# A change to a kernel

A Trainium2 kernel in raw Bass. Each change is traced through the code before it is run; then its result is given, and at the end why.

## The inputs

From the reference program:

~~~python
kernel_name = 'mk_perceiver_d2_seqx_r8_e969d4'
~~~

The reference program's inputs, by name, type and shape:

~~~text
x: float32 [16, 64, 256]
ctx_512: float32 [16, 128, 64]
L0_xattn_Wq: float32 [2048, 256]
L0_xattn_w_kc_q: float32 [16, 128, 192]
L0_xattn_w_kc_kv: float32 [16, 128, 64]
L0_xattn_W_qr: float32 [16, 192, 64]
L0_xattn_W_kr: float32 [16, 64, 64]
L0_xattn_Wo: float32 [256, 2048]
L0_attn_Wq: float32 [256, 256]
L0_attn_Wk: float32 [256, 256]
L0_attn_Wv: float32 [256, 256]
L0_attn_Wo: float32 [256, 256]
L0_ffn_SU_ug: float32 [256]
L0_ffn_SU_dp: float32 [1024]
L0_ffn_Wscale_ug: float32 [2048]
L0_ffn_Wscale_dp: float32 [256]
L0_ffn_W_up: float32 [1024, 256]
L0_ffn_W_gate: float32 [1024, 256]
L0_ffn_W_down: float32 [256, 1024]
L1_xattn_Wq: float32 [256, 256]
L1_xattn_Wkv_expand: float32 [512, 64]
L1_xattn_Wout: float32 [256, 256]
L1_attn_W_qkv: float32 [8192, 256]
L1_attn_W_z: float32 [4096, 256]
L1_attn_W_a: float32 [32, 256]
L1_attn_W_b: float32 [32, 256]
L1_attn_conv_w: float32 [8192, 4]
L1_attn_A_log: float32 [32]
L1_attn_dt_bias: float32 [32]
L1_attn_norm_w: float32 [128]
L1_attn_W_out: float32 [256, 4096]
L1_ffn_gate_w: float32 [32, 256]
L1_ffn_Wg: float32 [32, 96, 256]
L1_ffn_Wu: float32 [32, 96, 256]
L1_ffn_Wd: float32 [32, 256, 96]
~~~

## The kernel

This version passes the check below. Parts that the changes do not touch are left out, as marked.

~~~python
import numpy as np
import concourse.bass as bass
from concourse import mybir
from contextlib import ExitStack
F32 = mybir.dt.float32
ALU = mybir.AluOpType
ACT = mybir.ActivationFunctionType
AX = mybir.AxisListType
P = 128
B, S, D = 16, 64, 256
TILES = B * S // P
DC = D // P
L, DCTX = 128, 64
H0, K0, CQ, R0 = 16, 128, 192, 64
HQ = CQ // 2
NH, HD = 16, 16
PAIRS = NH // 2
INTER = 1024
IC = INTER // P
HK, HV, DK = 16, 32, 128
NE, TOPK, EI = 32, 8, 96
MC = NE * EI // P
MB = NE * EI // 512
LEVELS = 6
BIG = 1e30
def shape_constants():
# ... lines 27 to 54 left out
    sq, cq = rope(S, CQ)
    put("cosq", np.concatenate([cq[:, :HQ].T, cq[:, HQ:].T], axis=1))
    put("sinq", np.concatenate([sq[:, :HQ].T, sq[:, HQ:].T], axis=1))
    sk, ck = rope(L, DCTX)
    sk = sk * np.where(np.arange(DCTX) < DCTX // 2, -1.0, 1.0)
    put("cosk", ck)
    put("sink", sk)
# ... lines 62 to 70 stand in the diff
            return ctx.enter_context(nc.sbuf_tensor(name, shape, F32))
        def semaphores(ctx, names, phase=""):
            made = {n: nc.alloc_semaphore(phase + n) for n in names.split()}
            def retire():
                nc.clear_and_free_semaphores(list(made.values()))
                nc.all_engine_barrier()
            ctx.callback(retire)
            return made
        X = sb(root, "X", [P, TILES, D])
        con = sb(root, "con", [P, CONSTS.shape[1]])
        HT = sb(root, "HT", [P, DC, B * S])
        bn = sb(root, "bn", [P, 2, 6])
        mv = sb(root, "mv", [P, 2, 2])
        ve = sb(root, "ve", [P, 2, 1])
        rstd = sb(root, "rstd", [P, 2, 1])
        hn = sb(root, "hn", [P, 2, D])
        carrier = sb(root, "carrier", [P, 1])
        PS = root.enter_context(nc.psum_tensor("PS", [P, 8, 512], F32))
        def C(name, rows=P):
            o, n = CONST_AT[name]
            return con[0:rows, o:o + n]
        def over(ap, n):
            return ap.unsqueeze(1).broadcast_to([ap.shape[0], n, ap.shape[1]])
        def each(ap, n):
            return ap.unsqueeze(2).broadcast_to([ap.shape[0], ap.shape[1], n])
        def norm_stats(v, i, p, stats, n):
            v.bn_stats(bn[:, p, :], X[:, bass.ds(i * 2 + p, 1), :]).then_inc(stats, 1)
            v.wait_ge(stats, n * 4 + 1)
            v.memset(carrier[:, :], 0.0)
            v.bn_aggr(mv[:, p, :], bn[:, p, :]).then_inc(stats, 1)
            v.wait_ge(stats, n * 4 + 2)
            v.tensor_scalar(ve[:, p, :], mv[:, p, 1:2], 1e-5, None, ALU.add).then_inc(stats, 1)
        def norm_root(g, n, p, stats, rooted):
            g.wait_ge(stats, n * 4 + 3)
            g.tensor_tensor(rstd[:, p, :], ve[:, p, :], C("mhalf")[:, 0:1], ALU.pow).then_inc(rooted, 1)
        def norm_apply(v, i, p, stats, rooted, turned, n):
# ... lines 107 to 110 left out
        def norm_turn(pe, n, p, bank, stats, turned):
# ... lines 112 to 115 left out
        def hT_psum(bank):
            return PS[:, bank, 0:D].rearrange("p (c n) -> p c n", c=DC)
        mid = root.enter_context(ExitStack())
        kvr = sb(mid, "kvr", [P, B, DCTX])
        kvT = sb(mid, "kvT", [DCTX, B, L])
        cxT = sb(mid, "cxT", [DCTX, B, L])
        TTd = nc.dram_tensor("queries_scratch", (DCTX, B, H0, S), F32, kind="Internal").ap()
        W2 = sb(mid, "W2", [P, H0 // 2, D])
        with ExitStack() as ctx:
# ... lines 125 to 127 left out
            s = semaphores(ctx, "p0_in p0_x p0_kv p0_dve p0_stats0 p0_stats1 p0_root0 p0_root1 p0_turned0 p0_turned1 p0_hT0 p0_hT1")
            with nc.Block() as block:
                @block.sync
                def _(sp):
                    sp.dma_start(con[:, :], d["consts"]).then_inc(s["p0_x"], 16)
                    sp.dma_start(X[:, :, :], d["x"].rearrange("(n b) s c -> (b s) n c", b=2)).then_inc(s["p0_x"], 16)
                    sp.dma_start(cxT[:, :, :], d["ctxT"]).then_inc(s["p0_in"], 16)
# ... lines 135 to 138 left out
                def _(v):
# ... lines 140 to 146 left out
                    v.tensor_tensor(kvT[:, :, :], cxT[:, :, :], over(C("coskT", DCTX), B), ALU.mult).then_inc(s["p0_dve"], 1)
                    v.tensor_tensor(cxr[:, :, :], cxr[:, :, :], over(C("sinkT", DCTX), B), ALU.mult).then_inc(s["p0_dve"], 1)
                    v.tensor_tensor(kvr[:, :, :], cx[:, :, :], over(C("cosk"), B), ALU.mult).then_inc(s["p0_dve"], 1)
                    v.tensor_tensor(cr[:, :, :], cr[:, :, :], over(C("sink"), B), ALU.mult).then_inc(s["p0_dve"], 1)
                    v.wait_ge(s["p0_dve"], 2)
                    v.tensor_tensor(kvT[:, :, :], kvT[:, :, :], cxr[:, :, :], ALU.add).then_inc(s["p0_kv"], 1)
                    v.wait_ge(s["p0_dve"], 4)
                    v.tensor_tensor(kvr[:, :, :], kvr[:, :, :], cr[:, :, :], ALU.add).then_inc(s["p0_kv"], 1)
# ... lines 155 to 161 left out
                def _(pe):
                    for p in range(2):
                        pe.sem_inc(s[f"p0_turned{p}"], 1)
                    with pe.Fori(0, TILES // 2) as i:
                        for p in range(2):
                            pe.wait_ge(s[f"p0_hT{p}"], i + 1)
                            norm_turn(pe, i, p, p, s[f"p0_stats{p}"], s[f"p0_turned{p}"])
                @block.scalar
                def _(a):
                    for p in range(2):
                        a.sem_inc(s[f"p0_hT{p}"], 1)
                    with a.Fori(0, TILES // 2) as i:
# ... lines 174 to 183 stand in the diff
            cw = sb(ctx, "cw", [P, 2, DC, CQ])
            mw = sb(ctx, "mw", [HQ, 2, 2, DCTX])
            ra = sb(ctx, "ra", [HQ, 2, 512])
            rb = sb(ctx, "rb", [HQ, 2, 512])
            rc = sb(ctx, "rc", [HQ, 2, 512])
# ... lines 189 to 195 stand in the diff
                    def load(h, p):
                        sp.dma_start(wk[:, p, :], d["l0x_k"][bass.ds(h, 1), :, :].rearrange("a p n -> (a p) n")).then_inc(s[f"p1_w{p}"], 16)
                        sp.dma_start(wr[:, p, :], d["l0x_r"][bass.ds(h, 1), :, :].rearrange("a p n -> (a p) n")).then_inc(s[f"p1_w{p}"], 16)
# ... lines 199 to 204 stand in the diff
                            sp.dma_start(TTd[:, f * 8:(f + 1) * 8, bass.ds(h, 1), :].rearrange("p b a s -> p b (a s)"), tts[:, f, :].rearrange("p (b s) -> p b s", s=S)).then_inc(s[f"p1_st{f}"], 16)
                    with sp.Fori(0, H0 // 2 - 1) as i:
                        for p in range(2):
                            sp.wait_ge(s["p1_w2"], i * 2 + p + 1)
                            load(i * 2 + p + 2, p)
                            store(i * 2 + p)
                    for h in (H0 - 2, H0 - 1):
# ... lines 212 to 266 stand in the diff
                        return over(C(name, HQ)[:, c * S:(c + 1) * S], 512 // S)
                    def view(ap):
                        return ap.rearrange("p (b s) -> p b s", s=S)
                    with v.Fori(0, H0 // 2) as i:
                        for p in range(2):
                            h = i * 2 + p
                            for f in range(2):
                                prod, rope = s[f"p1_prod{f}"], s[f"p1_rope{f}"]
                                q0, q1 = view(PS[0:HQ, 2 + 2 * f, :]), view(PS[0:HQ, 3 + 2 * f, :])
                                v.wait_ge(s[f"p1_q{f}"], h + 1)
                                v.wait_ge(s[f"p1_t{f}"], h + 1)
# ... lines 278 to 280 left out
                                v.tensor_tensor(view(rd[:, f, :]), q0, table("sinq", 1), ALU.mult).then_inc(prod, 1)
                                v.wait_ge(prod, h * 4 + 2)
# ... lines 283 to 296 stand in the diff
                @block.sync
# ... lines 298 to 318 stand in the diff
        ctd = sb(ctx, "ctd", [DCTX, 2, 2, 2, S])
        hTd = sb(ctx, "hTd", [P, 2, DC, 2, 2, S])
        b1 = sb(ctx, "b1", [P, 2, 2048])
        b2 = sb(ctx, "b2", [P, 2, 2048])
        b3 = sb(ctx, "b3", [P, 2, 2048])
        hT = sb(ctx, "hT", [P, 2, DC, P])
        qT = sb(ctx, "qT", [P, 2, DC, P])
        oT = sb(ctx, "oT", [P, 2, DC, P])
# ... lines 327 to 333 stand in the diff
            return bass.ds(i * 2 + p, 1)
        def queries(p):
            return b1[0:DCTX, p, :].rearrange("p (b g n) -> p b g n", b=2, n=P)
        def probs0(p):
            return b2[:, p, :].rearrange("p (g l) -> p g l", l=L)
        def probsT0(p, b):
            return b1[:, p, b * 1024:(b + 1) * 1024].rearrange("p (g h s) -> p g h s", h=2, s=S)
        def ctxT(p):
            return b3[:, p, 0:1024].rearrange("p (g n) -> p g n", n=P)
        def keys(p, c, b):
            o = (c * 2 + b) * 512
            return b1[:, p, o:o + 512]
        def probs(p):
            return b2[:, p, 0:1024].rearrange("p (h s) -> p h s", s=S)
        def probsT(p):
            return b3[:, p, 0:1024].rearrange("p (g n) -> p g n", n=P)
        def banks(p, a, n):
            return PS[:, 4 * p + a:4 * p + a + n, :].rearrange("p k n -> p (k n)")
# ... lines 352 to 366 stand in the diff
                    sp.dma_start(kr[:, p, :, :], kvr[:, bass.ds(t * 2, 2), :]).then_inc(s[f"tt{p}"], 16)
# ... lines 368 to 374 stand in the diff
                    for p in range(2):
                        sp.wait_ge(s[f"aout{p}"], i * 2 + 2)
# ... lines 377 to 388 stand in the diff
                def turn(i, q, p):
                    norm_turn(pe, i * 4 + q, p, 4 * p, s[f"stats{p}"], s[f"turned{p}"])
                def attention(i, a, p):
                    n = i * 2 + a
                    wq, wo = (aw[:, :, 0:D], aw[:, :, 3 * D:4 * D]) if a == 0 else (xw[:, :, 0:D], xw[:, :, D:2 * D])
# ... lines 394 to 456 left out
                with pe.Fori(0, TURNS) as i:
# ... lines 458 to 491 left out
                    for p in range(2):
                        pe.wait_ge(s[f"fx{p}"], i + 1)
                        for c in range(DC):
                            pe.matmul(PS[:, 4 * p + 1, c * P:(c + 1) * P], C("had"), hT[:, p, 0, :], start=True, stop=False)
# ... lines 496 to 501 stand in the diff
                            for k in range(DC):
                                mm = pe.matmul(PS[:, 4 * p + m // 4, (m % 4) * P:(m % 4 + 1) * P], ug[:, k, m * P:(m + 1) * P],
                                               qT[:, p, k, :], start=(k == 0), stop=(k == DC - 1))
                        mm.then_inc(s[f"ug{p}"], 1)
                    for p in range(2):
                        pe.wait_ge(s[f"fy{p}"], i * 2 + 2)
                        for m in range(IC):
                            mm = pe.matmul(PS[:, 4 * p, 0:D], b3[:, p, m * P:(m + 1) * P], dn[:, m, :],
                                           start=(m == 0), stop=(m == IC - 1))
# ... lines 511 to 513 left out
                    narrow(i, 1)
                    for p in range(2):
                        turn(i, 3, p)
# ... lines 517 to 523 stand in the diff
                    n = i * 4 + q
                    a.wait_ge(s[f"turned{p}"], n + 2)
                    if q == 1:
                        for c in range(DC):
                            x = a.activation(hT[:, p, c, :], PS[:, 4 * p, c * P:(c + 1) * P], ACT.Copy, scale=su[:, c:c + 1])
                        x.then_inc(s[f"fx{p}"], 1)
                    elif q == 3:
                        a.activation(HT[:, :, bass.ds(i * 2 * P + p * P, P)], hT_psum(4 * p), ACT.Copy).then_inc(s[f"hT{p}"], 1)
                    else:
# ... lines 533 to 536 left out
                        a.activation(hT[:, p, :, :], hT_psum(4 * p), ACT.Copy).then_inc(s[f"hT{p}"], 1)
                def narrow(i, k):
                    n = i * 2 + k
                    for p in range(2):
                        a.wait_ge(s[f"qkv{p}"], n + 1)
                        a.activation(qT[:, p, :, :], PS[:, 4 * p + 2, 0:D].rearrange("p (c n) -> p c n", c=DC), ACT.Copy).then_inc(s[f"q{p}"], 1)
                        for h in range(2):
                            r = slice(64 * h, 64 * h + S)
                            a.activation(vb[r, p, :, h, :], PS[r, 4 * p + 1, :].rearrange("p (g h d) -> p g h d", h=2, d=HD)[:, :, h, :],
                                         ACT.Copy).then_inc(s[f"vv{p}"], 1)
# ... lines 547 to 549 left out
                    for p in range(2):
                        a.wait_ge(s[f"atp{p}"], n + 1)
                        a.activation(b3[:, p, 0:1024], banks(p, 0, 2), ACT.Copy).then_inc(s[f"apt{p}"], 1)
                    for p in range(2):
                        a.wait_ge(s[f"av{p}"], n + 1)
                        a.activation(oT[:, p, :, :], PS[:, 4 * p + 2, 0:D].rearrange("p (c n) -> p c n", c=DC), ACT.Copy).then_inc(s[f"ot{p}"], 1)
                with a.Fori(0, TURNS) as i:
# ... lines 557 to 559 left out
                    for p in range(2):
                        for b in range(2):
                            a.wait_ge(s[f"tp{p}"], i * 2 + b + 1)
                            a.activation(b1[:, p, b * 1024:(b + 1) * 1024], banks(p, 2 * b, 2), ACT.Copy).then_inc(s[f"pt{p}"], 1)
                    for p in range(2):
                        for b in range(2):
                            a.wait_ge(s[f"cx{p}"], i * 2 + b + 1)
                            a.activation(ctxT(p)[:, :, b * S:(b + 1) * S], PS[:, 4 * p + 2 * b, :].rearrange("p (g s) -> p g s", s=S),
                                         ACT.Copy).then_inc(s[f"ct{p}"], 1)
# ... lines 569 to 577 left out
                    for p in range(2):
                        a.wait_ge(s[f"ug{p}"], i + 1)
                        a.activation(b2[:, p, 0:1024], banks(p, 2, 2), ACT.Tanh, scale=0.5).then_inc(s[f"th{p}"], 1)
                    for p in range(2):
                        copy_hT(i, 2, p)
                    narrow(i, 1)
                    for p in range(2):
                        copy_hT(i, 3, p)
# ... lines 586 to 591 stand in the diff
                            norm_root(g, i * 4 + q, p, s[f"stats{p}"], s[f"root{p}"])
            @block.vector
# ... lines 594 to 601 stand in the diff
                        v.wait_ge(prep, k)
# ... lines 603 to 616 stand in the diff
                    v.reciprocal(rs[:, p, :], rs[:, p, :]).then_inc(sem, 1)
                    v.wait_ge(sem, n * 3 + 2)
                    v.tensor_tensor(x, x, each(rs[:, p, :], x.shape[2]), ALU.mult).then_inc(sem, 1)
                def residual(i, p, bank, ready, n, done):
                    v.wait_ge(ready, n)
                    v.tensor_tensor(X[:, tile(i, p), :], X[:, tile(i, p), :], PS[:, bank, 0:D].unsqueeze(1), ALU.add).then_inc(done, 1)
# ... lines 623 to 629 left out
                def narrow(i, a):
                    n = i * 2 + a
                    for p in range(2):
                        v.wait_ge(s[f"qkv{p}"], n + 1)
                        for c in range(DC):
                            for b in range(2):
                                o = D + c * P + b * S
                                v.tensor_tensor(keys(p, c, b).rearrange("p (h s) -> p h s", s=S),
                                                over(PS[:, 4 * p, o:o + S], 8), each(C("head"), S), ALU.mult).then_inc(s[f"kb{p}"], 1)
                    for p in range(2):
# ... lines 640 to 645 left out
                        v.tensor_reduce(mx[:, p, :], x, AX.X, ALU.max).then_inc(sem, 1)
                        v.wait_ge(sem, n * 3 + 2)
                        v.tensor_tensor(x, x, each(mx[:, p, :], S), ALU.subtract).then_inc(sem, 1)
# ... lines 649 to 653 left out
                with v.Fori(0, TURNS) as i:
                    for p in range(2):
                        v.wait_ge(s[f"sc{p}"], i + 1)
                        x, sem = banks(p, 0, 4).rearrange("p (g l) -> p g l", l=L), s[f"sm{p}"]
                        v.tensor_reduce(mx[:, p, :], x, AX.X, ALU.max).then_inc(sem, 1)
                        v.wait_ge(sem, i * 2 + 1)
                        v.tensor_tensor(probs0(p), x, each(mx[:, p, :], L), ALU.subtract).then_inc(sem, 1)
# ... lines 661 to 668 left out
                    for p in range(2):
                        v.wait_ge(s[f"th{p}"], i + 1)
                        v.scalar_tensor_tensor(b3[:, p, 0:1024], b2[:, p, 0:1024], 1.0, banks(p, 2, 2), ALU.add, ALU.mult).then_inc(s[f"fy{p}"], 1)
                        v.wait_ge(s[f"fy{p}"], i * 2 + 1)
                        v.tensor_tensor(b3[:, p, 0:1024], b3[:, p, 0:1024], banks(p, 0, 2), ALU.mult).then_inc(s[f"fy{p}"], 1)
# ... lines 674 to 678 left out
def phase3(nc, d, sb, semaphores, C, over, each, X, HT, PS, carrier):
    TK = B * S
    with ExitStack() as ctx:
        ga = sb(ctx, "ga", [P, TILES, 2 * HV])
        with ExitStack() as c2:
# ... lines 684 to 688 left out
            s = semaphores(c2, "ab_in ab_mm ab_v ab_a")
            av, bv = ab[:, :, 0:HV], ab[:, :, HV:2 * HV]
            ea, eb = e[:, :, 0:HV], e[:, :, HV:2 * HV]
            with nc.Block() as block:
                @block.sync
                def _(sp):
                    sp.dma_start(wab[:, :, :], d["gdn_ab"]).then_inc(s["ab_in"], 16)
                    sp.dma_start(al[:, :], d["gdn_al"].partition_broadcast(P)).then_inc(s["ab_in"], 16)
# ... lines 697 to 706 left out
                def _(v):
                    ps = PS[:, 0, :].rearrange("p (n h) -> p n h", n=TILES)
                    v.wait_ge(s["ab_mm"], 1)
                    v.tensor_tensor(av, ps[:, :, 0:HV], over(dtb[:, :], TILES), ALU.add).then_inc(s["ab_v"], 1)
# ... lines 711 to 763 left out
        s = semaphores(ctx, "win zin cin oin nin zz zt z2 pj tap conv th y sq ss kk gj gm dps e et ed nm rr rq av pd vt vc vs at ats "
# ... lines 765 to 773 left out
        def twice(ap):
            return ap.unsqueeze(2).broadcast_to([P, TILES, 2, S])
        def blocks(ap, b):
            return ap[64 * b:64 * b + S, :, 64 * b:64 * b + S]
        def bank(k):
# ... lines 779 to 785 stand in the diff
                def head(j):
                    return d["gdn_w"][bass.ds(j, 1), :, :].rearrange("a p n -> (a p) n")
# ... lines 788 to 1003 left out
            def _(a):
# ... lines 1005 to 1025 left out
                def split(dst, hv, b0, done):
                    for b in range(2):
                        a.activation(blocks(dst[:, hv, :, :], b),
                                     blocks(wide(b0).rearrange("p (n t) -> p n t", t=P), b), ACT.Copy).then_inc(done, 1)
# ... lines 1030 to 1164 left out
            def _(v):
# ... lines 1166 to 1200 left out
                def chain(j, beside):
# ... lines 1202 to 1206 left out
                    for k in range(1, LEVELS):
                        for hv in range(2):
                            v.wait_ge(s["x"], j * 10 + (k - 1) * 2 + hv + 1)
                            v.tensor_tensor(Xs[:, hv, :, :], bank(4 + hv), over(C(f"lvl{k}"), TILES), ALU.mult).then_inc(s["xs"], 1)
# ... lines 1211 to 1226 left out
                    for hv in range(2):
                        v.wait_ge(s["us"], j * 2 + hv + 1)
                        v.tensor_reduce(ms[:, hv, :], sq[:, hv, :].rearrange("p (n c) -> p n c", c=DK), AX.X, ALU.add).then_inc(s["ms"], 1)
# ... lines 1230 to 1237 left out
                    v.tensor_tensor(dl[:, 0, :, :], dl[:, 0, :, :], each(ms[:, 0, :], DK), ALU.mult).then_inc(s["og0"], 1)
# ... lines 1239 to 1262 left out
def phase4(nc, d, sb, semaphores, C, over, each, X, PS, carrier, norm_stats, norm_root, norm_apply, norm_turn, hT_psum):
    W = NE * EI
    with ExitStack() as ctx:
        wr = sb(ctx, "w_router", [P, DC, NE])
        wg = sb(ctx, "wg", [P, DC, W])
        wu = sb(ctx, "wu", [P, DC, W])
# ... lines 1269 to 1274 left out
        lm = sb(ctx, "lm", [P, 2, 1])
        top = sb(ctx, "top", [P, 2, TOPK])
        rep = sb(ctx, "rep", [P, 2, NE])
        rw = sb(ctx, "rw", [P, 2, NE])
        names = "stats root turned hT lgt le rt gu th y ht aT dn res"
        s = semaphores(ctx, "wsm wup wdn " + " ".join(f"{n}{p}" for n in names.split() for p in range(2)), "p4_")
        with nc.Block() as block:
# ... lines 1282 to 1289 stand in the diff
                for p in range(2):
                    pe.sem_inc(s[f"turned{p}"], 1)
                pe.wait_ge(s["wsm"], 16)
                with pe.Fori(0, TILES // 2) as i:
                    for p in range(2):
                        pe.wait_ge(s[f"res{p}"], i + 1)
                        norm_turn(pe, i, p, 4 * p, s[f"stats{p}"], s[f"turned{p}"])
                    for p in range(2):
                        pe.wait_ge(s[f"hT{p}"], i + 1)
# ... lines 1299 to 1308 stand in the diff
                                    mm = pe.matmul(PS[:, 4 * p + 2 * (m % 2) + o, :], hT[:, p, k, :], w[:, k, m * 512:(m + 1) * 512],
                                                   start=(k == 0), stop=(k == DC - 1))
                            mm.then_inc(s[f"gu{p}"], 1)
                    pe.wait_ge(s["wdn"], 16)
                    for p in range(2):
                        pe.wait_ge(s[f"y{p}"], (i + 1) * (2 * MB + 1) + 4)
                        for m in range(MB + 1):
                            if m < MB:
                                pe.wait_ge(s[f"aT{p}"], i * MB + m + 1)
# ... lines 1318 to 1321 left out
                            if m > 0:
                                pe.wait_ge(s[f"aT{p}"], i * MB + m + 2)
# ... lines 1324 to 1327 left out
                        mm.then_inc(s[f"dn{p}"], 1)
            @block.scalar
            def _(a):
                for p in range(2):
                    a.sem_inc(s[f"aT{p}"], 2)
                with a.Fori(0, TILES // 2) as i:
                    for p in range(2):
                        a.wait_ge(s[f"turned{p}"], i + 2)
                        a.activation(hT[:, p, :, :], hT_psum(4 * p), ACT.Copy).then_inc(s[f"hT{p}"], 1)
# ... lines 1337 to 1339 left out
                    for p in range(2):
                        for m in range(MB):
                            a.wait_ge(s[f"gu{p}"], i * MB + m + 1)
                            a.activation(th[:, p, m % 2, :], PS[:, 4 * p + 2 * (m % 2), :], ACT.Tanh, scale=0.5).then_inc(s[f"th{p}"], 1)
                    for p in range(2):
                        for m in range(MB):
                            a.wait_ge(s[f"ht{p}"], i * MB + m + 1)
                            a.activation(acT[:, p, m * 512:(m + 1) * 512], PS[:, 4 * p + m % 2, :], ACT.Copy).then_inc(s[f"aT{p}"], 1)
# ... lines 1348 to 1353 left out
            def _(v):
# ... lines 1355 to 1357 left out
                with v.Fori(0, TILES // 2) as i:
# ... lines 1359 to 1362 left out
                    for p in range(2):
                        rt = s[f"rt{p}"]
                        v.wait_ge(s[f"lgt{p}"], i + 1)
                        v.tensor_reduce(lm[:, p, :], PS[:, 4 * p + 3, 0:NE], AX.X, ALU.max).then_inc(rt, 1)
                        v.wait_ge(rt, i * 6 + 1)
                        v.tensor_scalar(lg[:, p, :], PS[:, 4 * p + 3, 0:NE], lm[:, p, :], None, ALU.subtract).then_inc(rt, 1)
                    for p in range(2):
# ... lines 1370 to 1376 left out
                        v.tensor_reduce(lm[:, p, :], top[:, p, :], AX.X, ALU.add).then_inc(rt, 1)
# ... lines 1378 to 1383 left out
                    for p in range(2):
                        yy = s[f"y{p}"]
                        y0 = i * (2 * MB + 1) + 4
                        for m in range(MB):
                            out = act[:, p, m * 512:(m + 1) * 512]
                            v.wait_ge(s[f"th{p}"], i * MB + m + 1)
# ... lines 1390 to 1392 left out
                        v.wait_ge(yy, y0 + 2 * MB)
                        x = act[:, p, :].rearrange("p (e i) -> p e i", i=EI)
                        v.tensor_tensor(x, x, each(rw[:, p, :], EI), ALU.mult).then_inc(yy, 1)
                    for p in range(2):
                        v.wait_ge(s[f"dn{p}"], i + 1)
                        t = bass.ds(i * 2 + p, 1)
                        v.tensor_tensor(X[:, t, :], X[:, t, :], PS[:, 4 * p + 2, 0:D].unsqueeze(1), ALU.add).then_inc(s[f"res{p}"], 1)
def layouts(i):
# ... lines 1401 to 1404 left out
    ctx = g["ctx_512"]
# ... lines 1406 to 1424 left out
    cw = g["L1_attn_conv_w"].reshape(-1, P, 4)
    wo = chunks(T(g["L1_attn_W_out"].T))
    packs = []
    for j in range(HK):
        blocks = (HK + j, j, 2 * HK + 2 * j, 2 * HK + 2 * j + 1)
        packs.append(np.concatenate(
            [np.concatenate([wqkv[:, :, b * P:(b + 1) * P] for b in blocks], axis=2).reshape(P, -1),
             wz[:, :, j * 2 * DK:(j + 1) * 2 * DK].reshape(P, -1),
             wo[:, 2 * j:2 * j + 2, :].reshape(P, -1)] + [cw[b] for b in blocks], axis=1))
# ... lines 1434 to 1437 left out
    n["moe_gate"] = chunks(T(g["L1_ffn_gate_w"].T))
    n["moe_g"] = chunks(T(g["L1_ffn_Wg"].reshape(-1, D).T))
# ... lines 1440 to 1446 stand in the diff
    nc = _bacc.Bacc("TRN2", target_bir_lowering=False, num_devices=1)
    arrays, args = {}, {}
    for name, a in layouts(inputs).items():
# ... lines 1450 to 1455 stand in the diff
~~~

## The check

Each version is built for the chip and then run in the instruction-level simulator with its race detector on. The run must end, and the outputs must be finite and agree with the reference within bounds. A version can fail by a data race, a semaphore race, a deadlock, NaN or inf, wrong values, a read of memory that it has not written, or a refusal by the build. The simulator fills memory that was never written with NaN and refuses most reads of bytes that still belong to an earlier tile.

## Change 1, to the kernel above

~~~diff
--- before.py
+++ after.py
@@ -62,9 +62,8 @@
     put("coskT", ck.T)
     put("sinkT", sk.T)
     return np.concatenate(cols, axis=1), at
-HEADS_RUN = HK
 CONSTS, CONST_AT = shape_constants()
-def build(nc, d, out, phases=5):
+def build(nc, d, out):
     root = ExitStack()
     with root:
         def sb(ctx, name, shape):
@@ -174,10 +173,13 @@
                         for p in range(2):
                             a.wait_ge(s[f"p0_turned{p}"], i + 2)
                             a.activation(HT[:, :, bass.ds(i * 2 * P + p * P, P)], hT_psum(p), ACT.Copy).then_inc(s[f"p0_hT{p}"], 1)
+        weights = (aw, xw, xkv, ug, dn, wsu, wsd, su, sud) = tuple(
+            sb(mid, name, shape) for name, shape in
+            (("aw", [P, DC, 4 * D]), ("xw", [P, DC, 2 * D]), ("xkv", [DCTX, 2 * D]), ("ug", [P, DC, 2 * INTER]), ("dn", [P, IC, D]),
+             ("wsu", [P, 2 * INTER]), ("wsd", [P, D]), ("su", [P, DC]), ("sud", [P, IC])))
         KW = D + CQ + DCTX + D
         RW = CQ + DCTX
-        if phases >= 1:
-          with ExitStack() as ctx:
+        with ExitStack() as ctx:
             wk = sb(ctx, "wk", [P, 2, KW])
             tts = sb(ctx, "tts", [DCTX, 2, 512])
             wr = sb(ctx, "wr", [R0, 2, RW])
@@ -189,7 +191,7 @@
             rd = sb(ctx, "rd", [HQ, 2, 512])
             r0 = sb(ctx, "r0", [HQ, 2, 512])
             r1 = sb(ctx, "r1", [HQ, 2, 512])
-            s = semaphores(ctx, "p1_w0 p1_w1 p1_c p1_mw p1_w2 p1_cs p1_ms p1_w2s p1_q0 p1_q1 p1_prod0 p1_prod1 p1_rope0 p1_rope1 p1_t0 p1_t1 p1_ts0 p1_ts1 p1_st0 p1_st1")
+            s = semaphores(ctx, "p1_w0 p1_w1 p1_c p1_mw p1_w2 p1_cs p1_ms p1_w2s p1_q0 p1_q1 p1_prod0 p1_prod1 p1_rope0 p1_rope1 p1_t0 p1_t1 p1_ts0 p1_ts1 p1_st0 p1_st1 p1_next")
             with nc.Block() as block:
                 @block.sync
                 def _(sp):
@@ -199,6 +201,15 @@
                     for p in range(2):
                         load(p, p)
                         sp.sem_inc(s[f"p1_st{p}"], 16)
+                    sp.dma_start(dn[:, :, :], d["ffn_dn"]).then_inc(s["p1_next"], 16)
+                    sp.dma_start(wsu[:, :], d["ffn_ws"].partition_broadcast(P)).then_inc(s["p1_next"], 16)
+                    sp.dma_start(ug[:, :, :], d["ffn_ug"]).then_inc(s["p1_next"], 16)
+                    sp.dma_start(wsd[:, :], d["ffn_wsd"].partition_broadcast(P)).then_inc(s["p1_next"], 16)
+                    sp.dma_start(su[:, :], d["ffn_su"]).then_inc(s["p1_next"], 16)
+                    sp.dma_start(sud[:, :], d["ffn_sud"]).then_inc(s["p1_next"], 16)
+                    sp.dma_start(aw[:, :, :], d["attn_w"]).then_inc(s["p1_next"], 16)
+                    sp.dma_start(xw[:, :, :], d["xattn_w"]).then_inc(s["p1_next"], 16)
+                    sp.dma_start(xkv[:, :], d["xattn_kv"]).then_inc(s["p1_next"], 16)
                     def store(h):
                         for f in range(2):
                             sp.wait_ge(s[f"p1_ts{f}"], h + 2)
@@ -212,55 +223,73 @@
                         store(h)
                     for f in range(2):
                         sp.wait_ge(s[f"p1_st{f}"], H0 * 16 + 16)
+                    sp.wait_ge(s["p1_next"], 9 * 16)
                 @block.tensor
                 def _(pe):
                     for f in range(2):
                         pe.sem_inc(s[f"p1_t{f}"], 1)
-                    with pe.Fori(0, H0 // 2) as i:
+                    def fold(i, p):
+                        pe.wait_ge(s[f"p1_w{p}"], i * 32 + 32)
+                        pe.wait_ge(s["p1_w2s"], i * 2 + p + 1)
+                        for c in range(DC):
+                            mm = pe.matmul(PS[:, 0, c * CQ:(c + 1) * CQ], wk[:, p, c * P:(c + 1) * P],
+                                           wk[:, p, D:D + CQ], start=True, stop=True)
+                        mm.then_inc(s["p1_c"], 1)
+                        for c in range(2):
+                            mm = pe.matmul(PS[0:HQ, 1, c * DCTX:(c + 1) * DCTX], wr[:, p, c * HQ:(c + 1) * HQ],
+                                           wr[:, p, CQ:RW], start=True, stop=True)
+                        mm.then_inc(s["p1_mw"], 1)
+                        pe.matmul(PS[64 * p:64 * p + DCTX, 1, P:P + D], wk[:, p, D + CQ:D + CQ + DCTX],
+                                  wk[:, p, D + CQ + DCTX:KW], start=True, stop=True).then_inc(s["p1_w2"], 1)
+                    def queries(i, p, last):
+                        h = i * 2 + p
+                        pe.wait_ge(s["p1_cs"], h + 1)
+                        for f in range(2):
+                            for c in range(2):
+                                for k in range(DC):
+                                    mm = pe.matmul(PS[0:HQ, 2 + 2 * f + c, :], cw[:, p, k, c * HQ:(c + 1) * HQ],
+                                                   HT[:, k, f * 512:(f + 1) * 512], start=(k == 0), stop=(k == DC - 1))
+                            mm.then_inc(s[f"p1_q{f}"], 1)
+                        pe.wait_ge(s["p1_ms"], h + 1)
+                        for f in range(2):
+                            pe.wait_ge(s[f"p1_rope{f}"], h * 2 + 2)
+                            pe.wait_ge(s[f"p1_ts{f}"], h + 1)
+                            pe.matmul(PS[0:DCTX, 6 + f, :], mw[:, p, 0, :], r0[:, f, :], start=True, stop=False)
+                            pe.matmul(PS[0:DCTX, 6 + f, :], mw[:, p, 1, :], r1[:, f, :], start=False, stop=True).then_inc(s[f"p1_t{f}"], 1)
+                            if f == 0 and not last:
+                                fold(i + p, 1 - p)
+                    fold(0, 0)
+                    with pe.Fori(0, H0 // 2 - 1) as i:
                         for p in range(2):
-                            h = i * 2 + p
-                            pe.wait_ge(s[f"p1_w{p}"], i * 32 + 32)
-                            pe.wait_ge(s["p1_w2s"], h + 1)
-                            for c in range(DC):
-                                mm = pe.matmul(PS[:, 0, c * CQ:(c + 1) * CQ], wk[:, p, c * P:(c + 1) * P],
-                                               wk[:, p, D:D + CQ], start=True, stop=True)
-                            mm.then_inc(s["p1_c"], 1)
-                            for c in range(2):
-                                mm = pe.matmul(PS[0:HQ, 1, c * DCTX:(c + 1) * DCTX], wr[:, p, c * HQ:(c + 1) * HQ],
-                                               wr[:, p, CQ:RW], start=True, stop=True)
-                            mm.then_inc(s["p1_mw"], 1)
-                            pe.matmul(PS[64 * p:64 * p + DCTX, 1, P:P + D], wk[:, p, D + CQ:D + CQ + DCTX],
-                                      wk[:, p, D + CQ + DCTX:KW], start=True, stop=True).then_inc(s["p1_w2"], 1)
-                            pe.wait_ge(s["p1_cs"], h + 1)
-                            for f in range(2):
-                                for c in range(2):
-                                    for k in range(DC):
-                                        mm = pe.matmul(PS[0:HQ, 2 + 2 * f + c, :], cw[:, p, k, c * HQ:(c + 1) * HQ],
-                                                       HT[:, k, f * 512:(f + 1) * 512], start=(k == 0), stop=(k == DC - 1))
-                                mm.then_inc(s[f"p1_q{f}"], 1)
-                            pe.wait_ge(s["p1_ms"], h + 1)
-                            for f in range(2):
-                                pe.wait_ge(s[f"p1_rope{f}"], h * 2 + 2)
-                                pe.wait_ge(s[f"p1_ts{f}"], h + 1)
-                                pe.matmul(PS[0:DCTX, 6 + f, :], mw[:, p, 0, :], r0[:, f, :], start=True, stop=False)
-                                pe.matmul(PS[0:DCTX, 6 + f, :], mw[:, p, 1, :], r1[:, f, :], start=False, stop=True).then_inc(s[f"p1_t{f}"], 1)
+                            queries(i, p, False)
+                    for p in range(2):
+                        queries(H0 // 2 - 1, p, p == 1)
                 @block.scalar
                 def _(a):
                     a.sem_inc(s["p1_w2s"], 1)
                     for f in range(2):
                         a.sem_inc(s[f"p1_ts{f}"], 1)
-                    with a.Fori(0, H0 // 2) as i:
+                    def folded(i, p):
+                        h = i * 2 + p
+                        a.wait_ge(s["p1_c"], h + 1)
+                        a.activation(cw[:, p, :, :], PS[:, 0, 0:DC * CQ].rearrange("p (c n) -> p c n", c=DC), ACT.Copy).then_inc(s["p1_cs"], 1)
+                        a.wait_ge(s["p1_w2"], h + 1)
+                        a.activation(mw[:, p, :, :], PS[0:HQ, 1, 0:2 * DCTX].rearrange("p (c n) -> p c n", c=2), ACT.Copy).then_inc(s["p1_ms"], 1)
+                        a.activation(W2[64 * p:64 * p + DCTX, bass.ds(i, 1), :], PS[64 * p:64 * p + DCTX, 1, P:P + D].unsqueeze(1), ACT.Copy).then_inc(s["p1_w2s"], 1)
+                    def queries(i, p, last):
+                        h = i * 2 + p
+                        for f in range(2):
+                            a.wait_ge(s[f"p1_t{f}"], h + 2)
+                            a.wait_ge(s[f"p1_st{f}"], h * 16 + 16)
+                            a.activation(tts[:, f, :], PS[0:DCTX, 6 + f, :], ACT.Copy).then_inc(s[f"p1_ts{f}"], 1)
+                            if f == 0 and not last:
+                                folded(i + p, 1 - p)
+                    folded(0, 0)
+                    with a.Fori(0, H0 // 2 - 1) as i:
                         for p in range(2):
-                            h = i * 2 + p
-                            a.wait_ge(s["p1_c"], h + 1)
-                            a.activation(cw[:, p, :, :], PS[:, 0, 0:DC * CQ].rearrange("p (c n) -> p c n", c=DC), ACT.Copy).then_inc(s["p1_cs"], 1)
-                            a.wait_ge(s["p1_w2"], h + 1)
-                            a.activation(mw[:, p, :, :], PS[0:HQ, 1, 0:2 * DCTX].rearrange("p (c n) -> p c n", c=2), ACT.Copy).then_inc(s["p1_ms"], 1)
-                            a.activation(W2[64 * p:64 * p + DCTX, bass.ds(i, 1), :], PS[64 * p:64 * p + DCTX, 1, P:P + D].unsqueeze(1), ACT.Copy).then_inc(s["p1_w2s"], 1)
-                            for f in range(2):
-                                a.wait_ge(s[f"p1_t{f}"], h + 2)
-                                a.wait_ge(s[f"p1_st{f}"], h * 16 + 16)
-                                a.activation(tts[:, f, :], PS[0:DCTX, 6 + f, :], ACT.Copy).then_inc(s[f"p1_ts{f}"], 1)
+                            queries(i, p, False)
+                    for p in range(2):
+                        queries(H0 // 2 - 1, p, p == 1)
                 @block.vector
                 def _(v):
                     def table(name, c):
@@ -283,14 +312,11 @@
                                 v.tensor_tensor(r0[:, f, :], ra[:, f, :], rb[:, f, :], ALU.subtract).then_inc(rope, 1)
                                 v.wait_ge(prod, h * 4 + 4)
                                 v.tensor_tensor(r1[:, f, :], rc[:, f, :], rd[:, f, :], ALU.add).then_inc(rope, 1)
-        if phases >= 2:
-            phase2(nc, d, sb, semaphores, C, over, each, X, HT, PS, carrier, bn, mv, ve, rstd, hn, kvr, kvT, cxT, TTd, W2,
-                   norm_stats, norm_root, norm_apply, norm_turn, hT_psum)
+        phase2(nc, d, sb, semaphores, C, over, each, X, HT, PS, carrier, bn, mv, ve, rstd, hn, kvr, kvT, cxT, TTd, W2, weights,
+               norm_stats, norm_root, norm_apply, norm_turn, hT_psum)
         mid.close()
-        if phases >= 3 and phases != 9:
-            phase3(nc, d, sb, semaphores, C, over, each, X, HT, PS, carrier)
-        if phases >= 4:
-            phase4(nc, d, sb, semaphores, C, over, each, X, PS, carrier, norm_stats, norm_root, norm_apply, norm_turn, hT_psum)
+        phase3(nc, d, sb, semaphores, C, over, each, X, HT, PS, carrier)
+        phase4(nc, d, sb, semaphores, C, over, each, X, PS, carrier, norm_stats, norm_root, norm_apply, norm_turn, hT_psum)
         with ExitStack() as ctx:
             s = semaphores(ctx, "stored")
             with nc.Block() as block:
@@ -298,21 +324,14 @@
                 def _(sp):
                     sp.dma_start(out.rearrange("(n b) s c -> (b s) n c", b=2), X[:, :, :]).then_inc(s["stored"], 16)
                     sp.wait_ge(s["stored"], 16)
-def phase2(nc, d, sb, semaphores, C, over, each, X, HT, PS, carrier, bn, mv, ve, rstd, hn, kvr, kvT, cxT, TTd, W2,
+def phase2(nc, d, sb, semaphores, C, over, each, X, HT, PS, carrier, bn, mv, ve, rstd, hn, kvr, kvT, cxT, TTd, W2, weights,
            norm_stats, norm_root, norm_apply, norm_turn, hT_psum):
     PER_P = ("tt sc sm ex nr tp pt cx ct out res "
              "qkv q vv kb asc asm aex anr atp apt av ot aout ares "
              "stats root turned hT "
              "fx fh fhs ug th fy fo fres")
     with ExitStack() as ctx:
-        aw = sb(ctx, "aw", [P, DC, 4 * D])
-        xw = sb(ctx, "xw", [P, DC, 2 * D])
-        xkv = sb(ctx, "xkv", [DCTX, 2 * D])
-        ug = sb(ctx, "ug", [P, DC, 2 * INTER])
-        dn = sb(ctx, "dn", [P, IC, D])
-        wsd = sb(ctx, "wsd", [P, D])
-        su = sb(ctx, "su", [P, DC])
-        sud = sb(ctx, "sud", [P, IC])
+        aw, xw, xkv, ug, dn, wsu, wsd, su, sud = weights
         kt = sb(ctx, "kt", [DCTX, 2, 2, L])
         kr = sb(ctx, "kr", [P, 2, 2, DCTX])
         ct = sb(ctx, "ct", [DCTX, 2, 2, S])
@@ -327,7 +346,7 @@
         vb = sb(ctx, "vb", [P, 2, 2 * PAIRS, 2, HD])
         mx = sb(ctx, "mx", [P, 2, 16])
         rs = sb(ctx, "rs", [P, 2, 16])
-        s = semaphores(ctx, "w_attn w_ffn ws_in f_prep f_pe f_act vzero "
+        s = semaphores(ctx, "f_prep f_scale f_pe f_act vzero "
                        + " ".join(f"{n}{p}" for n in PER_P.split() for p in range(2)), "p2_")
         TURNS = TILES // 2
         def tile(i, p):
@@ -352,15 +371,6 @@
         with nc.Block() as block:
             @block.sync
             def _(sp):
-                sp.dma_start(dn[:, :, :], d["ffn_dn"]).then_inc(s["w_ffn"], 16)
-                sp.dma_start(b2[:, 0, :], d["ffn_ws"].partition_broadcast(P)).then_inc(s["ws_in"], 16)
-                sp.dma_start(ug[:, :, :], d["ffn_ug"]).then_inc(s["ws_in"], 16)
-                sp.dma_start(wsd[:, :], d["ffn_wsd"].partition_broadcast(P)).then_inc(s["ws_in"], 16)
-                sp.dma_start(su[:, :], d["ffn_su"]).then_inc(s["ws_in"], 16)
-                sp.dma_start(sud[:, :], d["ffn_sud"]).then_inc(s["ws_in"], 16)
-                sp.dma_start(aw[:, :, :], d["attn_w"]).then_inc(s["w_attn"], 16)
-                sp.dma_start(xw[:, :, :], d["xattn_w"]).then_inc(s["w_attn"], 16)
-                sp.dma_start(xkv[:, :], d["xattn_kv"]).then_inc(s["w_attn"], 16)
                 def load(t, p):
                     sp.dma_start(b1[0:DCTX, p, :], TTd[:, bass.ds(t * 2, 2), :, :].rearrange("p b h s -> p (b h s)")).then_inc(s[f"tt{p}"], 16)
                     sp.dma_start(kt[:, p, :, :], kvT[:, bass.ds(t * 2, 2), :]).then_inc(s[f"tt{p}"], 16)
@@ -368,7 +378,6 @@
                     sp.dma_start(ct[:, p, :, :], cxT[:, bass.ds(t * 2, 2), 0:S]).then_inc(s[f"tt{p}"], 16)
                     for w in range(2):
                         sp.dma_start(ctd[:, p, :, w, :], cxT[:, bass.ds(t * 2, 2), 0:S]).then_inc(s[f"tt{p}"], 16)
-                sp.wait_ge(s["f_prep"], 13)
                 for p in range(2):
                     load(p, p)
                 with sp.Fori(0, TURNS - 1) as i:
@@ -377,12 +386,10 @@
                         load(i * 2 + p + 2, p)
             @block.tensor
             def _(pe):
-                pe.wait_ge(s["w_ffn"], 16)
                 for k in range(4):
                     mm = pe.matmul(PS[:, k, :], C("had"), dn[:, 2 * k:2 * k + 2, :], start=True, stop=True)
                 mm.then_inc(s["f_pe"], 1)
-                pe.wait_ge(s["w_attn"], 48)
-                pe.wait_ge(s["f_prep"], 14)
+                pe.wait_ge(s["f_act"], 1)
                 pe.wait_ge(s["vzero"], 1)
                 for p in range(2):
                     pe.sem_inc(s[f"turned{p}"], 1)
@@ -496,6 +503,7 @@
                             mm = pe.matmul(PS[:, 4 * p + 1, c * P:(c + 1) * P], C("nhad" if c else "had"), hT[:, p, 1, :],
                                            start=False, stop=True)
                         mm.then_inc(s[f"fh{p}"], 1)
+                    pe.wait_ge(s["f_scale"], 2)
                     for p in range(2):
                         pe.wait_ge(s[f"fhs{p}"], i + 1)
                         for m in range(2 * IC):
@@ -517,7 +525,7 @@
             @block.scalar
             def _(a):
                 a.wait_ge(s["f_pe"], 1)
-                a.activation(b1[:, 0, :], PS[:, 0:4, :].rearrange("p k n -> p (k n)"), ACT.Copy).then_inc(s["f_act"], 1)
+                a.activation(b2[:, 0, :], PS[:, 0:4, :].rearrange("p k n -> p (k n)"), ACT.Copy).then_inc(s["f_act"], 1)
                 for p in range(2):
                     a.sem_inc(s[f"hT{p}"], 1)
                 def copy_hT(i, q, p):
@@ -586,6 +594,12 @@
             @block.gpsimd
             def _(g):
                 g.memset(vb[:, :, :, :, :], 0.0).then_inc(s["vzero"], 1)
+                for k in range(DC):
+                    g.tensor_tensor(ug[:, k, :], ug[:, k, :], wsu[:, :], ALU.mult)
+                g.wait_ge(s["f_prep"], 7)
+                g.tensor_tensor(dn[:, :, :], dn[:, :, :], each(sud[:, :], D), ALU.mult).then_inc(s["f_scale"], 1)
+                g.wait_ge(s["f_scale"], 1)
+                g.tensor_tensor(dn[:, :, :], dn[:, :, :], over(wsd[:, :], IC), ALU.mult).then_inc(s["f_scale"], 1)
                 with g.Fori(0, TURNS) as i:
                     for q in range(4):
                         for p in range(2):
@@ -594,8 +608,8 @@
             def _(v):
                 prep = s["f_prep"]
                 v.wait_ge(s["f_act"], 1)
-                src, k = b1[:, 0, :], 0
-                for st, dst in ((1, b3[:, 0, :]), (2, b1[:, 1, :]), (4, dn[:, :, :].rearrange("p c n -> p (c n)"))):
+                src, k = b2[:, 0, :], 0
+                for st, dst in ((1, b3[:, 0, :]), (2, b2[:, 1, :]), (4, dn[:, :, :].rearrange("p c n -> p (c n)"))):
                     a0 = src.rearrange("p (g two n) -> p g two n", two=2, n=st * D)
                     o0 = dst.rearrange("p (g two n) -> p g two n", two=2, n=st * D)
                     if k:
@@ -603,14 +617,7 @@
                     v.tensor_tensor(o0[:, :, 0, :], a0[:, :, 0, :], a0[:, :, 1, :], ALU.add).then_inc(prep, 1)
                     v.tensor_tensor(o0[:, :, 1, :], a0[:, :, 0, :], a0[:, :, 1, :], ALU.subtract).then_inc(prep, 1)
                     src, k = dst, k + 2
-                v.wait_ge(s["ws_in"], 80)
-                for k in range(DC):
-                    v.tensor_tensor(ug[:, k, :], ug[:, k, :], b2[:, 0, :], ALU.mult)
                 v.tensor_scalar(sud[:, :], sud[:, :], INTER ** -0.5 / 2, None, ALU.mult).then_inc(prep, 1)
-                v.wait_ge(prep, 7)
-                v.tensor_tensor(dn[:, :, :], dn[:, :, :], each(sud[:, :], D), ALU.mult).then_inc(prep, 1)
-                v.wait_ge(prep, 8)
-                v.tensor_tensor(dn[:, :, :], dn[:, :, :], over(wsd[:, :], IC), ALU.mult).then_inc(prep, 6)
                 def softmax_tail(x, p, sem, n):
                     v.tensor_reduce(rs[:, p, :], x, AX.X, ALU.add).then_inc(sem, 1)
                     v.wait_ge(sem, n * 3 + 1)
@@ -779,7 +786,7 @@
             return PS[:, k, :].rearrange("p (n s) -> p n s", s=S)
         def flat(ap):
             return ap.rearrange("p n c -> p (n c)")
-        LAST = HEADS_RUN - 1
+        LAST = HK - 1
         with nc.Block() as block:
             @block.sync
             def _(sp):
@@ -1282,8 +1289,10 @@
             @block.sync
             def _(sp):
                 sp.dma_start(wr[:, :, :], d["moe_gate"]).then_inc(s["wsm"], 16)
-                sp.dma_start(wg[:, :, :], d["moe_g"]).then_inc(s["wup"], 16)
-                sp.dma_start(wu[:, :, :], d["moe_u"]).then_inc(s["wup"], 16)
+                for m in range(MB):
+                    b = slice(m * 512, (m + 1) * 512)
+                    sp.dma_start(wg[:, :, b], d["moe_g"][:, :, b]).then_inc(s["wup"], 16)
+                    sp.dma_start(wu[:, :, b], d["moe_u"][:, :, b]).then_inc(s["wup"], 16)
                 sp.dma_start(wd[:, :, :], d["moe_d"]).then_inc(s["wdn"], 16)
             @block.tensor
             def _(pe):
@@ -1299,10 +1308,10 @@
                         for k in range(DC):
                             mm = pe.matmul(PS[:, 4 * p + 3, 0:NE], hT[:, p, k, :], wr[:, k, :], start=(k == 0), stop=(k == DC - 1))
                         mm.then_inc(s[f"lgt{p}"], 1)
-                    pe.wait_ge(s["wup"], 32)
                     for p in range(2):
                         pe.wait_ge(s[f"rt{p}"], i * 6 + 2)
                         for m in range(MB):
+                            pe.wait_ge(s["wup"], (m + 1) * 32)
                             pe.wait_ge(s[f"y{p}"], i * (2 * MB + 1) + 2 * m + 2)
                             for w, o in ((wg, 0), (wu, 1)):
                                 for k in range(DC):
@@ -1440,7 +1449,6 @@
     n["moe_u"] = chunks(T(g["L1_ffn_Wu"].reshape(-1, D).T))
     n["moe_d"] = chunks(T(g["L1_ffn_Wd"].transpose(0, 2, 1).reshape(-1, D)))
     return {k: T(v) for k, v in n.items()}
-PHASES = 5
 def kernel(**inputs):
     import concourse.bacc as _bacc
     from concourse.bass_utils import run_bass_kernel_spmd as _run
@@ -1450,6 +1458,6 @@
         arrays[f"in_{name}"] = a
         args[name] = nc.dram_tensor(f"in_{name}", a.shape, mybir.dt.from_np(a.dtype), kind="ExternalInput").ap()
     out = nc.dram_tensor("out_x", (B, S, D), F32, kind="ExternalOutput").ap()
-    build(nc, args, out, PHASES)
+    build(nc, args, out)
     r = _run(nc, [arrays], core_ids=[0])
     return r.results[0]["out_x"]
~~~

### Trace

1. Hunks in order.
 - `HEADS_RUN`, `phases` and `PHASES` go; `LAST = HK - 1`.
 - Nine weight tiles move from phase 2 into `mid`; `wsu` [P, 2048] is new.
 - Phase 1 gains `p1_next`, nine weight DMAs and a wait of 144.
 - Phase 1 PE and ScalarE are pipelined into `fold`/`queries` and `folded`/`queries` (banks 0, 1, 2-7; `cw`, `mw`, `W2`).
 - Phase 2 drops `w_attn`, `w_ffn`, `ws_in` and adds `f_scale`; Hadamard scratch moves from `b1` to `b2`.
 - SP drops its wait on `f_prep`; PE waits on `f_act` instead; `ug` and `dn` scaling moves to GpSimd.
 - Phase 4 splits the loads of `wg` and `wu` into `MB` blocks on `wup`, and PE waits per block.

2. Space. The weights are 8+4+2+16+8+8+1 = 47 KiB plus 40 B per partition. Phase 1's own tiles: 6+4+2+3+1+24 = 40 KiB. Phase 2's: 10 (`kt`, `kr`, `ct`, `ctd`, `hTd`) + 48 + 6 + 4 = 68 KiB plus 256 B. With `mid`'s other 28 and root's 18, phase 2 holds about 161 KiB plus `con`, whose width is not printed. The net growth in phase 2 is `wsu`, 8 KiB. The usable figure in the Trainium skill's SBUF page is about 208 KiB, so there is ample room.

3. Who writes the weights before phase 2 reads them? Nine DMAs give 9 × 16 = 144, and SP ends with `sp.wait_ge(s["p1_next"], 9 * 16)`. That is the whole total, so no partial count can satisfy it. Phase 1 then retires through `nc.all_engine_barrier()`. `dn`, `wsu`, `su`, `sud`, `aw`, `xw` and `xkv` all carry those names in phase 2. The removed waits lose nothing.

4. Phase 1, first trips. `fold(0, 0)` needs `p1_w0` ≥ 32 and `p1_w2s` ≥ 1, the latter from ScalarE's initial increment. It sets `p1_c`, `p1_mw`, `p1_w2` to 1. ScalarE's `folded(0, 0)` gives `p1_cs` 1, `p1_ms` 1, `p1_w2s` 2. PE's queries for h=0 write banks 2-5, then bank 6, raising `p1_t0` to 2, then run `fold(0, 1)`: `p1_w1` ≥ 32, `p1_w2s` ≥ 2. ScalarE copies bank 6 and runs `folded(0, 1)`. Both engines follow the same order, so neither waits on work the other has queued later.

5. Middle and last trips. At i=3, p=1 (h=7) `fold(4, 0)` waits `p1_w0` ≥ 160 and `p1_w2s` ≥ 9, which is `folded` for head 7 complete; banks 0 and 1 are therefore free. SP's iteration for head 6 issued head 8's load after `p1_w2` ≥ 7. The loop covers `fold` up to head 14; `queries(7, 0, False)` folds head 15; `queries(7, 1, True)` folds none. That is 16 folds against 16 loads.

6. Can `folded(h+1)` overwrite `cw[:, 1 - p]` or `mw[:, 1 - p]` under a reader? Their last readers are head h-1's matmuls, issued before `fold(h+1)`. The skill's TensorE page says matmuls complete in program order, and ScalarE waits for `p1_c` and `p1_w2` from that fold. Head h's second T product uses the other slot. `r0`/`r1` stay behind VectorE's wait on `p1_t{f}`, banks 2-5 behind `p1_rope{f}`, and `tts` behind `p1_st{f}`. Closed.

7. Phase 2 scratch. ScalarE writes `b2[:, 0, :]`; VectorE goes `b2[:,0]` → `b3[:,0]` → `b2[:,1]` → `dn`, with `v.wait_ge(prep, k)` at 2 and 4. `b1` is untouched by preparation, so SP's immediate loads into it meet no user. Could `probs0(1)` overwrite `b2[:, 1]` while the third stage reads it? Before it comes `v.wait_ge(sem, i * 2 + 1)` on a later `tensor_reduce` in VectorE's FIFO. That closes it. Banks 0-3 are free to PE after `f_act` ≥ 1.

8. GpSimd scaling. The operands are fp32 in SBUF, no PSUM. `f_prep` counts 2+2+2 plus 1 for `sud`, reaching exactly 7, so `dn` and `sud` are final before the first `dn` product; the second waits for `f_scale` ≥ 1. The `ug` products carry no increment, but each core works through its own share in order, so the later `f_scale` increment follows them. PE waits `f_scale` ≥ 2 before `ug` and, later on the same queue, `dn`. GpSimd needs only VectorE's prep, which needs only `f_act`, so there is no cycle with `norm_root`.

9. Phase 4. `MB` = 32 × 96 / 512 = 6, so SP issues 12 DMAs with
 `sp.dma_start(wg[:, :, b], ...).then_inc(s["wup"], 16)` and the same for `wu`. No wait stands between them. The total is 192. PE now runs `pe.wait_ge(s["wup"], (m + 1) * 32)` for thresholds 32, 64, ..., 192, where the old code waited for the full 32 of two DMAs.

10. Does 32 mean that block 0 of both tensors landed? Each DMA's 16 is sixteen separate +1 writes by independent SDMA engines. With 128 partitions outermost, all 16 engines take part. If fifteen engines have each finished three DMAs and one has finished none, the count is 45, above 32, while that engine's partitions of `wg` block 0 are not written. The skill's DMA page warns of exactly this: DMAs in flight sharing a semaphore let a later one's early completions fill an earlier threshold, and issue on one queue gives no completion order.

11. Is there another line that orders the blocks? PE's other waits beside it are `rt{p}` and `y{p}`, from VectorE on router and activation work, unrelated to the loads. `wsm` covers only `wr`. At m=0..4 the threshold is below the outstanding total, so any of the later DMAs' increments can meet it. Only m=5, at 192, is exact. By i=1 all has been met. The first pass is open.

12. Weighing. Phases 1 and 2 close on named waits. The fault is the five partial thresholds on `wup`, which increments of different unordered DMAs can satisfy; the unordered read of `wg`/`wu` is its consequence. It exists in the program on every schedule, whether or not data is actually late. The forecast is a semaphore race in phase 4; the doubt is whether the detector treats DMAs of one queue as completing in order.

Verdict before the run: it fails with a semaphore race (chance of passing: 22 in 100).

### Result

The version failed with a semaphore race.

~~~text
SemaphoreRace: PE (I-5060) waits for semaphore $101 p4_wup >= 32, which can be met by SP (I-4331) (incremented it to 16), SP (I-4332) (incremented it to 32) and also by SP (I-4339) (incremented it to 144), SP (I-4340) (incremented it to 160): on hardware the wait may pass after either.
~~~

## Trying a fix

Step 10 found it. PE's `p4_wup >= 32` is meant to count the first two block DMAs, I-4331 and I-4332, but I-4339 and I-4340, which reach 144 and 160, can also supply it. Each block needs its own semaphore, whose full total is 32.

~~~diff
--- before.py
+++ after.py
@@ -1285,5 +1285,5 @@
         rw = sb(ctx, "rw", [P, 2, NE])
         names = "stats root turned hT lgt le rt gu th y ht aT dn res"
-        s = semaphores(ctx, "wsm wup wdn " + " ".join(f"{n}{p}" for n in names.split() for p in range(2)), "p4_")
+        s = semaphores(ctx, "wsm wdn " + " ".join(f"wup{m}" for m in range(MB)) + " " + " ".join(f"{n}{p}" for n in names.split() for p in range(2)), "p4_")
         with nc.Block() as block:
             @block.sync
@@ -1292,6 +1292,6 @@
                 for m in range(MB):
                     b = slice(m * 512, (m + 1) * 512)
-                    sp.dma_start(wg[:, :, b], d["moe_g"][:, :, b]).then_inc(s["wup"], 16)
-                    sp.dma_start(wu[:, :, b], d["moe_u"][:, :, b]).then_inc(s["wup"], 16)
+                    sp.dma_start(wg[:, :, b], d["moe_g"][:, :, b]).then_inc(s[f"wup{m}"], 16)
+                    sp.dma_start(wu[:, :, b], d["moe_u"][:, :, b]).then_inc(s[f"wup{m}"], 16)
                 sp.dma_start(wd[:, :, :], d["moe_d"]).then_inc(s["wdn"], 16)
             @block.tensor
@@ -1312,5 +1312,5 @@
                         pe.wait_ge(s[f"rt{p}"], i * 6 + 2)
                         for m in range(MB):
-                            pe.wait_ge(s["wup"], (m + 1) * 32)
+                            pe.wait_ge(s[f"wup{m}"], 32)
                             pe.wait_ge(s[f"y{p}"], i * (2 * MB + 1) + 2 * m + 2)
                             for w, o in ((wg, 0), (wu, 1)):
~~~

Each `wup{m}` receives exactly two increments of 16 and PE waits for 32, so no other block's DMA can meet the wait, and later trips find it met. Phase 4 now makes 36 semaphores instead of 31, fewer than phase 2's, and retires them through the same callback. The split loads stay. The remaining doubt is a second fault in the rewritten phases 1 and 2 that the first message hid; the traced waits there close. Chance of passing: 88 in 100.

The patched version passed the check.

The run confirms that the check accepts per-block waits; the patched version was not run on a chip. The patch cures the fault: each `wup{m}` has two increments of 16, and the wait for 32 is their whole sum. It gives up neither the split loads nor the early start on block 0, and costs five more semaphores. The printed lines show no other place to mend. The hunks of phases 1 and 2 passed only together with the rest.

## Why change 1 failed

The deciding rule is on the Trainium skill's DMA page: a DMA's 16 is made of separate per-engine increments, so DMAs in flight on one semaphore can fill an earlier threshold. Before the change, `pe.wait_ge(s["wup"], 32)` was safe because 32 was the whole total of its two DMAs. A chip would be harmed too: by that page PE could multiply with a block that has not fully landed.

The trace in hindsight. The forecast was right. Steps 9 and 10 decided it and hold. Step 11 rightly sets m=5 apart, since 6 × 32 = 192 is the whole total. Step 1 miscounts: eight weight tiles move from phase 2 (`aw`, `xw`, `xkv`, `ug`, `dn`, `wsd`, `su`, `sud`), and the new `wsu` is the ninth; the verdict does not rest on it. The result settles step 12's doubt about "whether the detector treats DMAs of one queue as completing in order": it does not take that order for granted here. Step 11 describes `y{p}` partly from left-out VectorE lines; the fault does not depend on them. The trace named no second fault, and the patched version's pass showed none.

To carry over. When one load is split into blocks so that compute can start early, check that every increment a wait does not count is ordered after that wait or after the increments it counts; a partial threshold over several unordered DMAs on one semaphore does not identify which of them landed.
